# Language-model layer: embedding, ALiBi attention with null keys, mixture of experts

A Trainium2 kernel in raw Bass, and a series of changes to it. Each change is traced through the code, then its result is given.

The kernel embeds each batch row, runs causal attention for one pair of heads at a time, and ends with a gated mixture of experts. With 2048 tokens a row, D = 256, 16 heads of 64 and NN = 2, T is 16, TK 17, PG 9, NP 8 and PAIR 88. A single list, `plan`, gives every step a time; after sorting, each engine issues its own steps in that order, so pairs overlap in a software pipeline. TensorE puts its results in PSUM banks, two of which, from `M0`, are shared by nine kinds of step in turn; ScalarE and VectorE empty them, Pool does roots, sums and gathers, and the sync queue moves data. Between engines only counting semaphores order anything: a consumer waits for the producer's count, and a producer that reuses a slot waits for its last reader.

## The inputs

The reference program's inputs, by name, type and shape:

~~~text
x: int32 [2, 2048]
L0_tok_weight: float32 [256, 50257]
L0_tok_bias: float32 [256]
L0_attn_norm_g: float32 [256]
L0_attn_norm_b: float32 [256]
L0_attn_Wq: float32 [256, 1024]
L0_attn_Wkv: float32 [256, 2048]
L0_attn_q_scale: float32 [64]
L0_attn_k_scale: float32 [64]
L0_attn_null_kv: float32 [16, 4, 64]
L0_attn_Wout: float32 [1024, 256]
L0_ffn_gate_w: float32 [8, 256]
L0_ffn_lb_bias: float32 [8]
L0_ffn_w1: float32 [8, 256, 256]
L0_ffn_w2: float32 [8, 256, 256]
L0_ffn_cfc: float32 [256, 256]
L0_ffn_cproj: float32 [256, 256]
~~~

## The kernel

This version passes the check below. Parts that the changes do not touch are left out, as marked.

~~~python
import concourse.bass as bass
from concourse import mybir
from contextlib import ExitStack
def lm_tower_kernel(nc, x, table, tok_bias, norm_g, norm_b, Wq, Wkv, q_scale, k_scale, null_kv, Wout,
                    gate_w, lb_bias, w1, w2, cfc, cproj, out):
    fp32, fp16, bf16 = mybir.dt.float32, mybir.dt.float16, mybir.dt.bfloat16
    i32, u32 = mybir.dt.int32, mybir.dt.uint32
    ALU = mybir.AluOpType
    ACT = mybir.ActivationFunctionType
    AX = mybir.AxisListType
    NB, N = x.shape
    V, D = table.shape
    DH = q_scale.shape[0]
    H = Wq.shape[1] // DH
    NN = null_kv.shape[1] // 2
    E, HF = w1.shape[0], w1.shape[2]
    C = D // 128
    FC = HF // 128
    T = N // 128
    G = 4
    GW = G * 128
    NG = T // G
    NP = H // 2
    NK = N + NN
    TK = T + 1
    PG = T // 2 + 1
    EA = E + 1
    PAIRS = NB * NP
    start = 2.0 ** -0.5
    SLOPE = [start * start ** i for i in range(H)]
    QK_SCALE = 8.0
    LN_EPS = 1e-5
    NEG = -1e30
    ROWS = (64, 0)
    SPAN = (slice(0, 65), slice(0, 128))
# ... lines 36 to 40 left out
    BLKS = len(blocks)
    PAIR = 2 * BLKS
    last_block = [max(m for m in range(BLKS) if blocks[m][0] == ig) for ig in range(NG)]
    def block_of(m):
        return (m % 2, *blocks[m // 2])
# ... lines 46 to 53 left out
    UNITS = len(units)
    SLOTS = NG + 1
    last_unit = [max(n for n in range(UNITS) if units[n][0] // G == ig) for ig in range(NG)]
    WR = 512 + NN
    PB = 6
    AB = 3
    DVE_SUMS = ((NG - 1, 1),)
# ... lines 61 to 72 left out
    def at(time, kind, *which):
        plan.append((round(time, 4), len(plan), kind, which))
    def embed(b, t0, step):
        for e in range(T // 2):
            s = t0 + step * e
            at(s, "embed", b, e)
            at(s + 0.6, "root1", b, e)
            at(s + 1.8, "norm1", b, e)
            at(s + 2.4, "root2", b, e)
            at(s + 3.6, "norm2", b, e)
            for u in (2 * e, 2 * e + 1):
                at(s + 4.6 + 0.8 * (u % 2), "turn_x", b, u)
                at(s + 5.1 + 0.8 * (u % 2), "store_x", b, u)
    def project(t, t0, step):
        at(t0 - 60, "load_proj", t)
        at(t0 + 40, "load_out", t)
        for s in range(TK):
            s0 = t0 + step * s
            at(s0, "proj", t, s)
            at(s0 + 0.5, "square", t, s)
            at(s0 + 1.2, "ssq", t, s)
            at(s0 + 1.3, "inv_norm", t, s)
            at(s0 + 2.6, "unit", t, s)
            if s == 0:
                at(s0 + 2.7, "null_v", t)
            if s % 2 == 1 or s == T:
                g = s // 2
                at(s0 + 3.5, "high", t, g)
                at(s0 + 4.3, "low", t, g)
                at(s0 + 5.3, "turn", t, g)
                at(s0 + 5.8, "keep", t, g)
                at(s0 + 5.9, "copy_low", t, g)
    def maxima(t, t0, step):
        for n in range(UNITS):
            s0 = t0 + step * n
            at(s0, "scores_a", t, n)
            at(s0 + 0.6, "max", t, n)
            if n in last_unit:
                ig = last_unit.index(n)
                at(s0 + 0.9, "shift", t, ig)
                at(s0 + 1.7, "turn_shift", t, ig)
                at(s0 + 2.3, "keep_shift", t, ig)
                at(s0 + 2.4, "put_shift", t, ig)
    wout_from = [-1000.0]
    def attend(t, t0):
        for m in range(PAIR):
            at(t0 + m - 0.9 * (m % 2), "scores", t, m)
            at(t0 + m - 0.9 * (m % 2) + 0.5, "exp", t, m)
            at(t0 + m - 0.9 * (m % 2) + 1.4, "sum_p", t, m)
            at(t0 + (m | 1) + 1.9, "values", t, m)
        for ig in range(NG):
            e0 = t0 + 2 * last_block[ig] + 1
            at(e0 + 2.6, "sums", t, ig)
            at(e0 + 3.2, "divide", t, ig)
            for k in range(G):
                w0 = max(e0 + 5.3, wout_from[0] + 2)
                wout_from[0] = w0
                at(w0, "wout", t, ig, k)
                at(w0 + 0.6, "add_o", t, ig, k)
    def gate(b, t0, step):
        for e in range(T // 2):
            s = t0 + step * e
            at(s, "norm3", b, e)
            at(s + 0.8, "root3", b, e)
            at(s + 2.0, "norm_y", b, e)
            for u in (2 * e, 2 * e + 1):
                at(s + 3.0 + 0.8 * (u % 2), "turn_y", b, u)
                at(s + 3.5 + 0.8 * (u % 2), "store_y", b, u)
                at(s + 5.4 + 0.8 * (u % 2), "logits", b, u)
                at(s + 6.0 + 0.8 * (u % 2), "keep_g", b, u)
        at(t0 + step * T // 2 + 6, "sigmoid", b)
        at(t0 + step * T // 2 + 7, "route", b)
    def experts(b, t0):
        for m in range(EA * NG):
            s = t0 + 3 * m
            at(s, "first", b, m)
            at(s + 0.5, "relu", b, m)
            at(s + 1.0, "hidden", b, m)
            for k in range(2):
                at(s + 3.2 + 0.2 * k, "second", b, m, k)
                at(s + 3.8 + 0.2 * k, "add_y", b, m, k)
            if m // NG == EA - 1:
                at(s + 4.2, "store", b, m % NG)
    for u in range(T):
        at(-57 + 0.6 * u, "gather", 0, u)
    embed(0, -51, 2.2)
    at(-47, "constants")
    at(-46, "null_sum")
    at(-45, "null_root")
    at(-44, "null_unit")
    at(-43, "null_turn")
    at(-42, "null_keep")
    project(0, -45, 1.6)
    maxima(0, -20, 0.9)
    for t in range(1, PAIRS):
        project(t, PAIR * t - 70, 5.0)
        maxima(t, PAIR * t - 34, 1.85)
    for t in range(PAIRS):
        at(PAIR * t - 38 if t else -25, "tables", t)
        attend(t, PAIR * t)
    for b in range(1, NB):
        for u in range(T):
            at(PAIR * (b * NP - 4) + BLKS + 3 + 2.4 * u, "gather", b, u)
        embed(b, PAIR * (b * NP - 1) - 62, 10)
    for b in range(NB - 1):
        gate(b, PAIR * (PAIRS - 1) + 2, 4.5)
    TAIL = PAIR * PAIRS + 14
    at(PAIR * (PAIRS - 1) + 1, "load_experts")
    gate(NB - 1, TAIL + 1, 4.5)
    for b in range(NB):
        experts(b, TAIL + 3 * EA * NG * b)
    plan.sort()
    SHARED = ("proj", "sums", "turn_shift", "wout", "turn", "turn_x", "turn_y", "logits", "null_turn")
# ... lines 186 to 192 left out
    with ctx:
        def sb(name, shape, dt=fp32):
            return ctx.enter_context(nc.sbuf_tensor(name, shape, dt))
        def sem(name):
            return ctx.enter_context(nc.semaphore(name))
# ... lines 198 to 240 left out
        STK, LOW, VT = 2 * NK, 2 * NK, TK * 2 * DH
# ... lines 242 to 263 left out
        GATE = EA * (C * HF + FC * D)
# ... lines 265 to 269 left out
        ps = ctx.enter_context(nc.psum_tensor("ps", [128, 8, 512], fp32))
        def bank(b):
            return ps[:, b, :]
        def bank16(b):
            return ps[:, b, :].bitcast(fp16)
        A0, S0, O0, M0 = 0, 2, 4, 6
        c_par = sem("c_par")
        e_par = sem("e_par")
        c_pool = sem("c_pool")
        c_dve = sem("c_dve")
        null_sq_ready = sem("null_sq_ready")
        null_n_ready = sem("null_n_ready")
        null_u_ready = sem("null_u_ready")
        null_turned = sem("null_turned")
        nsq_ready = sem("nsq_ready")
        var_eps = [sem(f"var_eps{i}") for i in range(3)]
        null_ready = sem("null_ready")
        chain = sem("chain")
        idx_in = sem("idx_in")
        gathered = [sem(f"gathered{i}") for i in range(NB * T // 2)]
# ... lines 290 to 342 left out
        NPAR = 8
        RELEASE = {"proj": p_read, "sums": rl_ready, "turn_shift": aug_kept, "wout": w_added, "turn": ta_done,
                   "turn_x": xt_out, "turn_y": yt_out, "logits": lg_ready, "null_turn": null_ready}
        POOL_FIRST, POOL_ALL = [0], [0]
        def need(eng, s, n):
            if n > 0:
                eng.wait_ge(s, n)
        def shared_of(kind, *which):
            return bank(M0 + shared[(kind, which)][0] % 2)
        def shared16_of(kind, *which):
            return bank16(M0 + shared[(kind, which)][0] % 2)
        block = ctx.enter_context(nc.Block())
        @block.sync
        def _(sp):
            with nc.allow_non_contiguous_dma(reason="token numbers"):
                sp.dma_start(idx[:, :, :], x.rearrange("b (t p) -> p b t", p=128)).then_inc(idx_in, 16)
            sp.dma_start(bias_bc[:, :], tok_bias.partition_broadcast(128)).then_inc(c_par, 16)
            with nc.allow_non_contiguous_dma(reason="small parameter columns"):
                sp.dma_start(g_col[:, :], norm_g.rearrange("(c p) -> p c", p=128)).then_inc(c_par, 16)
                sp.dma_start(b_col[:, :], norm_b.rearrange("(c p) -> p c", p=128)).then_inc(c_par, 16)
            sp.dma_start(scl[:, :], q_scale.partition_broadcast(128)).then_inc(c_par, 16)
            sp.dma_start(k_scl, k_scale.partition_broadcast(128)).then_inc(c_par, 16)
            sp.dma_start(lb_bc[:, :], lb_bias.partition_broadcast(128)).then_inc(c_par, 16)
            sp.dma_start(gw[:, :, :], gate_w.rearrange("(c p) e -> p c e", p=128)).then_inc(c_par, 16)
            nkv = null_kv.rearrange("h (n t) d -> (h n) t d", t=2)
            sp.dma_start(null_k[:, :], nkv[:, 0, :]).then_inc(c_par, 16)
            nv = null_kv.rearrange("(q a) (n t) d -> n q a t d", t=2, a=2)
            wq_v = Wq.rearrange("(c p) (n m) -> p c n m", p=128, m=128)
            wkv_v = Wkv.rearrange("(c p) (z n m) -> p c z n m", p=128, m=128, z=2)
            wo_v = Wout.rearrange("(n p) d -> n p d", p=128)
            def load_proj(t):
                p, r = t % NP, t % 2
                need(sp, proj_done, TK * (t - 1))
                sp.dma_start(wqkv[:, r, :, 0:128], wq_v[:, :, p, :]).then_inc(wqkv_in[r], 16)
                sp.dma_start(wqkv[:, r, :, 128:256], wkv_v[:, :, 0, p, :]).then_inc(wqkv_in[r], 16)
                sp.dma_start(wqkv[:, r, :, 256:384], wkv_v[:, :, 1, p, :]).then_inc(wqkv_in[r], 16)
            def load_out(t):
                p, r = t % NP, t % 2
                need(sp, w_ready, T * (t - 1))
                sp.dma_start(wo[:, r, :], wo_v[p, :, :]).then_inc(wo_in[r], 16)
            def null_v(t):
                p, r = t % NP, t % 2
                sp.wait_ge(v_read, TK * t + 1)
                sp.dma_start(vt[r][0:NN, 0, :, :], nv[:, p, :, 1, :]).then_inc(nv_in[r], 16)
            def copy_low(t, g):
# ... lines 388 to 391 left out
                if g < PG - 1:
                    col = slice(256 * g, 256 * g + 256)
                    for hd in range(2):
                        sp.dma_start(low[r][DH * hd:DH * hd + DH, 0, hd, col], stk[r][0:DH, 0, hd, col]).then_inc(low_in[g], 16)
                else:
                    col = slice(N, NK)
                for hd in range(2):
                    sp.dma_start(low[r][DH * hd:DH * hd + DH, 1, hd, col], stk[r][DH:128, 1, hd, col]).then_inc(low_in[g], 16)
            def put_shift(t, ig):
                k = NG * t + ig
                sp.wait_ge(aug_kept, k + 1)
                for hd in range(2):
                    row = ROWS[hd]
                    sp.dma_start(low[t % 2][row:row + 1, 0, hd, GW * ig:GW * ig + GW],
                                 augs[G * hd:G * hd + G, k % 2, :]).then_inc(aug_in[ig], 16)
            def load_experts():
                sp.wait_ge(s_ready, PAIR * (PAIRS - 1))
                sp.wait_ge(pv_done, PAIR * (PAIRS - 1))
                sp.dma_start(w1s[:, 0:E, :, :], w1.rearrange("e (c p) f -> p e c f", p=128)).then_inc(e_par, 16)
                sp.dma_start(w2s[:, 0:E, :, :], w2.rearrange("e (c p) d -> p e c d", p=128)).then_inc(e_par, 16)
                sp.dma_start(w1s[:, E, :, :], cfc.rearrange("(c p) f -> p c f", p=128)).then_inc(e_par, 16)
                sp.dma_start(w2s[:, E, :, :], cproj.rearrange("(c p) d -> p c d", p=128)).then_inc(e_par, 16)
            def store(b, ig):
                sp.wait_ge(h2_added, 2 * (EA * NG * b + (EA - 1) * NG + ig + 1))
                sp.dma_start(out.rearrange("b (t p) d -> b p t d", p=128)[b, :, G * ig:G * ig + G, :],
                             h[:, b, G * ig:G * ig + G, :]).then_inc(stored, 16)
# ... lines 418 to 434 left out
        def _(pool):
            n = [0]
            def made(ins):
                n[0] += 1
                ins.then_inc(c_pool, 1)
                pool.wait_ge(c_pool, n[0])
            made(pool.memset(ident[:, :], 0.0))
            made(pool.affine_select(out=ident[:, :], in_=ident[:, :], compare_op=ALU.not_equal, fill=1.0, base=0,
                                    pattern=[[-1, 128]], channel_multiplier=1))
            made(pool.memset(minus_half[:, :], -0.5))
            made(pool.tensor_copy(ident16[:, :], ident[:, :]))
            POOL_FIRST[0] = n[0]
            def gather(b, u):
                pool.indirect_dma_start(h[:, b, u, :], None, table[:, :],
                                        bass.IndirectOffsetOnAxis(ap=idx[:, b, u:u + 1], axis=0),
                                        bounds_check=V - 1, oob_is_err=False).then_inc(gathered[b * T // 2 + u // 2], 16)
            def constants():
                made(pool.memset(mask_a[:, :], 0.0))
                made(pool.memset(mask_b[:, :], 0.0))
                for i in range(H):
                    made(pool.memset(slopes[:, i:i + 1], SLOPE[i]))
                    made(pool.memset(back[:, i:i + 1], -SLOPE[i] * WR))
                made(pool.affine_select(out=mask_a[:, :], in_=mask_a[:, :], compare_op=ALU.is_ge, fill=NEG, base=NN,
                                        pattern=[[-1, 128 + NN]], channel_multiplier=1))
                made(pool.affine_select(out=mask_b[:, :], in_=mask_b[:, :], compare_op=ALU.is_ge, fill=NEG, base=0,
                                        pattern=[[1, 128]], channel_multiplier=-1))
                ok = dict(allow_small_or_imprecise_dtypes=True)
                made(pool.iota(key_pos[:, :], pattern=[[128, TK]], base=-128 * (T - G), channel_multiplier=1, **ok))
                made(pool.iota(group_pos[:, :], pattern=[[GW, NG], [0, G]], base=0, channel_multiplier=0, **ok))
                pool.wait_ge(c_par, 16 * NPAR)
                made(pool.iota(iota8[:, :], pattern=[[1, E]], base=0, channel_multiplier=0, **ok))
                made(pool.iota(pos[:, :], pattern=[[1, WR]], base=0, channel_multiplier=0, **ok))
                made(pool.iota(key0[:, :, :], pattern=[[0, T], [512, SLOTS]], base=0, channel_multiplier=0, **ok))
                for it, c, k0, w, diag in units:
                    if diag:
                        made(pool.memset(key0[:, it, c:c + 1], float(k0 + w)))
                made(pool.tensor_tensor(btab[:, :, :], key_pos[:, :].unsqueeze(1).to_broadcast([128, H, TK]),
                                        slopes[:, :].unsqueeze(2).to_broadcast([128, H, TK]), ALU.mult))
                made(pool.tensor_tensor(scl[:, :], scl[:, :], k_scl, ALU.mult))
                made(pool.tensor_scalar(scl[:, :], scl[:, :], QK_SCALE, None, ALU.mult))
                POOL_ALL[0] = n[0]
                pool.tensor_tensor(null_sq[:, :], null_k[:, :], null_k[:, :], ALU.mult).then_inc(null_sq_ready, 1)
            def null_root():
                pool.wait_ge(null_n_ready, 1)
                pool.tensor_scalar(null_n[:, :], null_n[:, :], 1e-24, None, ALU.max).then_inc(null_r_ready, 1)
                pool.wait_ge(null_r_ready, 1)
                pool.tensor_tensor(null_n[:, :], null_n[:, :], minus_half[0:H * NN, 0:1], ALU.pow).then_inc(null_r_ready, 1)
            def root(k, b, e):
                n = b * T // 2 + e + 1
                us = slice(2 * e, 2 * e + 2)
                pool.wait_ge(var_ready[k], n)
                pool.tensor_scalar(var[:, k, b, us], mv[:, k, b, us, 1], LN_EPS, None, ALU.add).then_inc(var_eps[k], 1)
                pool.wait_ge(var_eps[k], n)
                pool.tensor_tensor(rstd[:, k, b, us], var[:, k, b, us], minus_half[:, 0:2], ALU.pow).then_inc(rstd_ready[k], 1)
            def inv_norm(t, s):
                n = TK * t + s
                rows, c0 = (128, 0) if s < T else (NN, 2)
                pool.wait_ge(ssq_ready, n + 1)
                pool.tensor_scalar(nsq[0:rows, s % 2, c0:4], ssq[0:rows, s % 2, c0:4], 1e-24, None, ALU.max).then_inc(nsq_ready, 1)
                pool.wait_ge(nsq_ready, n + 1)
                need(pool, qk_read, n - 1)
                pool.tensor_tensor(rnorm[0:rows, s % 2, c0:4], nsq[0:rows, s % 2, c0:4], minus_half[0:rows, c0:4], ALU.pow).then_inc(rnorm_ready, 1)
            def sum_p(t, m):
                n = PAIR * t + m
                hd, ig, jt, rows, c0 = block_of(m)
                on_dve, count = summed[n]
                if on_dve or (ig > 0 and jt == 0):
                    return
                i = 2 * (NG * t + ig) + hd
                a = acc[0:rows, i % AB, c0:GW]
                p = probs[0:rows, n % PB, 0:GW - c0]
                pool.wait_ge(exp_done, n + 1)
                need(pool, sum_pool, count - 1)
                if jt == (1 if ig else 0):
                    need(pool, l_ready, (i - AB) // 2 + 1)
                if ig == 0 and jt == 0:
                    pool.tensor_copy(a, p).then_inc(sum_pool, 1)
                else:
                    first = ig > 0 and jt == 1
                    pool.tensor_tensor(a, probs[0:rows, (n - 2) % PB, 0:GW] if first else a, p, ALU.add).then_inc(sum_pool, 1)
            for _, _, kind, which in plan:
                if kind == "sum_p":
                    sum_p(*which)
                if kind == "constants":
                    constants()
                elif kind == "gather":
                    if which == (0, 0):
                        pool.wait_ge(idx_in, 16)
                    gather(*which)
                elif kind == "null_root":
                    null_root()
                elif kind in ("root1", "root2", "root3"):
                    root(int(kind[4]) - 1, *which)
                elif kind == "inv_norm":
                    inv_norm(*which)
        @block.scalar
        def _(act):
            def null_keep():
                act.wait_ge(null_turned, 1)
                nc.scalar.activation(null_ka[:, :], shared16_of("null_turn")[:, 0:H * NN], ACT.Copy).then_inc(null_ready, 1)
            def store_x(b, u):
                src = shared_of("turn_x", b, u)
                act.wait_ge(xt_ready, T * b + u + 1)
                act.wait_ge(c_par, 16 * NPAR)
                need(act, proj_done, TK * (NP * b - 1) + u + 2)
                nc.scalar.activation(xT[:, :, NN + 128 * u:NN + 128 * u + 128], src[:, 0:C * 128].rearrange("p (c n) -> p c n", c=C), ACT.Copy)
                for c in range(C):
                    last = nc.scalar.activation(xnT[:, c, 128 * u:128 * u + 128], src[:, (C + c) * 128:(C + c + 1) * 128], ACT.Identity,
                                                bias=b_col[:, c:c + 1], scale=g_col[:, c:c + 1])
                last.then_inc(xt_out, 1)
            def square(t, s):
                n = TK * t + s
                rows, c0 = (128, 0) if s < T else (NN, 128)
                p = shared_of("proj", t, s)
                act.wait_ge(proj_done, n + 1)
                need(act, ssq_ready, n - 1)
                nc.scalar.activation(sq[0:rows, s % 2, c0:256], p[0:rows, c0:256], ACT.Square).then_inc(sq_ready, 1)
                need(act, pv_done, PAIR * (t - 1))
# ... lines 553 to 556 left out
            def high(t, g):
                act.wait_ge(qk_read, TK * t + min(2 * g + 2, TK))
                need(act, tr_done, PG * t + g - 1)
                if g < PG - 1:
# ... lines 561 to 565 left out
            def keep(t, g):
                r = t % 2
                src = shared16_of("turn", t, g)
                act.wait_ge(tr_done, PG * t + g + 1)
                need(act, s_ready, PAIR * (t - 1))
                if g < PG - 1:
# ... lines 572 to 576 left out
                if g == 0:
                    p = t % NP
                    act.wait_ge(ta_done, PG * t + 1)
                    nc.scalar.activation(stk[r][:, 1, :, 0:NN], null_ka[:, 2 * NN * p:2 * NN * (p + 1)].rearrange("p (a n) -> p a n", a=2),
                                         ACT.Copy).then_inc(nk_in, 1)
            def exp(t, m):
# ... lines 583 to 585 left out
                z = jt - G * ig + T - G
                act.wait_ge(s_ready, n + 1)
                need(act, pv_done, n - PB + 1)
                if n >= PB:
                    on_dve, count = summed[n - PB]
                    act.wait_ge(sum_dve if on_dve else sum_pool, count)
                nc.scalar.activation(probs[0:rows, n % PB, 0:w], bank(S0 + n % 2)[0:rows, 0:w], ACT.Exp,
                                     bias=btab[0:rows, hh, z:z + 1]).then_inc(exp_done, 1)
            def tables(t):
                if t == 0:
                    act.wait_ge(c_pool, POOL_ALL[0])
                need(act, a_read, 2 * UNITS * t)
                need(act, aug_ready, NG * t)
                for hd in range(2):
                    hh = 2 * (t % NP) + hd
                    slope = slopes[:, hh:hh + 1]
                    nc.scalar.activation(tab_l[:, hd, :], pos[:, 0:512], ACT.Copy, scale=slope).then_inc(tab_ready, 1)
                    nc.scalar.activation(tab_r[:, hd, :], pos[:, :], ACT.Identity, bias=back[:, hh:hh + 1], scale=slope).then_inc(tab_ready, 1)
                    nc.scalar.activation(tab_k[:, hd, :, :], key0[:, :, :], ACT.Copy, scale=slope).then_inc(tab_ready, 1)
                    nc.scalar.activation(tab_g[:, hd, :], group_pos[:, :], ACT.Copy, scale=slope).then_inc(tab_ready, 1)
            def store_y(b, u):
                act.wait_ge(yt_ready, T * b + u + 1)
                nc.scalar.activation(yT[b][:, :, 128 * u:128 * u + 128],
                                     shared_of("turn_y", b, u)[:, 0:C * 128].rearrange("p (c n) -> p c n", c=C),
                                     ACT.Copy).then_inc(yt_out, 1)
            def sigmoid(b):
                act.wait_ge(lg_ready, T * (b + 1))
                nc.scalar.activation(sig[:, :, :], lg[:, :, :], ACT.Exp, scale=-1.0).then_inc(ex_ready, 1)
            def relu_(b, m):
                n = EA * NG * b + m
                act.wait_ge(h1_ready, n + 1)
                need(act, hid_ready, n - 1)
                z = S0 + 2 * (n % 2)
                nc.scalar.activation(relu[:, n % 2, :, :], ps[:, z:z + FC, :], ACT.Relu).then_inc(relu_ready, 1)
            for _, _, kind, which in plan:
# ... lines 621 to 636 left out
                elif kind == "relu":
                    relu_(*which)
                elif kind == "null_keep":
                    null_keep()
        @block.vector
        def _(dve):
            nd = [0]
            def step(ins):
                nd[0] += 1
                ins.then_inc(chain, 1)
                return nd[0]
            def link(ins):
                dve.wait_ge(chain, step(ins))
            for i in range(2):
                link(nc.vector.memset(low[i][0:DH, :, 1, :], 0.0))
                for hd in range(2):
                    step(nc.vector.memset(low[i][ROWS[hd]:ROWS[hd] + 1, 1, hd, :], 1.0))
            step(nc.vector.memset(mx[:, :, :, :], NEG))
            step(nc.vector.memset(xT[:, :, 0:NN], 0.0))
            nc.vector.memset(ones[:, :], 1.0).then_inc(c_dve, 1)
            dve.wait_ge(c_dve, 1)
            def stats_of(k, b, e, rows):
                got = [step(nc.vector.bn_stats(stats[:, (2 * k + u) % 4, :], rows[u])) for u in range(2)]
                for u in range(2):
                    dve.wait_ge(chain, got[u])
                    last = nc.vector.bn_aggr(mv[:, k, b, 2 * e + u, :], stats[:, (2 * k + u) % 4, :])
                last.then_inc(var_ready[k], 1)
            def embed_(b, e):
                us = slice(2 * e, 2 * e + 2)
                dve.wait_ge(gathered[b * T // 2 + e], 32)
                dve.wait_ge(c_par, 16 * NPAR)
                link(nc.vector.tensor_tensor(h[:, b, us, :], h[:, b, us, :], bias_bc[:, :].unsqueeze(1).to_broadcast([128, 2, D]), ALU.add))
                stats_of(0, b, e, [h[:, b, 2 * e + u, :] for u in range(2)])
            def norm1(b, e):
                dve.wait_ge(rstd_ready[0], b * T // 2 + e + 1)
                need(dve, xt_ready, b * T + 2 * e - 2)
                for u in (2 * e, 2 * e + 1):
                    last = step(nc.vector.tensor_scalar(xs[:, u % 4, :], h[:, b, u, :], mv[:, 0, b, u, 0:1], rstd[:, 0, b, u:u + 1],
                                                        ALU.subtract, ALU.mult))
                dve.wait_ge(chain, last)
                stats_of(1, b, e, [xs[:, (2 * e + u) % 4, :] for u in range(2)])
            def norm2(b, e):
                dve.wait_ge(rstd_ready[1], b * T // 2 + e + 1)
                need(dve, xt_ready, b * T + 2 * e)
                for u in (2 * e, 2 * e + 1):
                    nc.vector.tensor_scalar(xn[:, u % 2, :], xs[:, u % 4, :], mv[:, 1, b, u, 0:1], rstd[:, 1, b, u:u + 1],
                                            ALU.subtract, ALU.mult).then_inc(x_ready, 1)
            def null_sum():
                dve.wait_ge(null_sq_ready, 1)
                nc.vector.tensor_reduce(null_n[:, :], null_sq[:, :], AX.X, ALU.add).then_inc(null_n_ready, 1)
            def null_unit():
                dve.wait_ge(null_r_ready, 2)
                dve.wait_ge(c_pool, POOL_ALL[0])
                link(nc.vector.tensor_scalar(null_k[:, :], null_k[:, :], null_n[:, 0:1], None, ALU.mult))
                link(nc.vector.tensor_tensor(null_k[:, :], null_k[:, :], scl[0:H * NN, :], ALU.mult))
                link(nc.vector.tensor_copy(null_blk[:, 1, :], null_k[:, :]))
                nc.vector.tensor_tensor(null_blk[:, 0, :], null_k[:, :], null_blk[:, 1, :], ALU.subtract).then_inc(null_u_ready, 1)
            def ssq_(t, s):
                n = TK * t + s
                rows, c0 = (128, 0) if s < T else (NN, 2)
                dve.wait_ge(sq_ready, n + 1)
                need(dve, nsq_ready, n - 1)
                nc.vector.tensor_reduce(ssq[0:rows, s % 2, c0:4], sq[0:rows, s % 2, 64 * c0:256].rearrange("p (a d) -> p a d", d=DH),
                                        AX.X, ALU.add).then_inc(ssq_ready, 1)
            def unit(t, s):
                n, g = TK * t + s, s // 2
                rows = 128 if s < T else NN
                dve.wait_ge(rnorm_ready, n + 1)
                dve.wait_ge(p_read, n + 1)
                q, k = [tqk[0:rows, g % 2, 256 * z + 128 * (s % 2):256 * z + 128 * (s % 2) + 128].rearrange("p (a d) -> p a d", d=DH)
                        for z in range(2)]
                if s < T:
                    nc.vector.tensor_tensor(q, q, rnorm[0:rows, s % 2, 0:2].unsqueeze(2).to_broadcast([rows, 2, DH]), ALU.mult)
                for hd in range(2):
                    last = nc.vector.scalar_tensor_tensor(out=k[:, hd, :], in0=k[:, hd, :], scalar=rnorm[0:rows, s % 2, 2 + hd:3 + hd],
                                                          in1=scl[0:rows, :], op0=ALU.mult, op1=ALU.mult)
                last.then_inc(qk_read, 1)
# ... lines 714 to 725 left out
            def max_(t, n):
# ... lines 727 to 732 left out
                for hd in range(2):
                    tab = tab_r[:, hd, WR - w:] if diag else tab_l[:, hd, 0:w]
                    dve.wait_ge(a_ready, 2 * (UNITS * t + n) + hd + 1)
                    nc.vector.tensor_tensor_reduce(bank(A0 + hd)[:, 0:w], bank(A0 + hd)[:, 0:w], tab, 1.0, NEG, ALU.add, ALU.max,
                                                   mx[:, hd, it, c:c + 1]).then_inc(a_read, 1)
            def shift(t, ig):
                k = NG * t + ig
# ... lines 740 to 742 left out
                dve.wait_ge(mk_ready, k + 1)
                nc.vector.tensor_reduce(rowmax[:, :, :], mk[:, :, :, :], AX.X, ALU.max).then_inc(max_ready, 1)
                dve.wait_ge(max_ready, k + 1)
                need(dve, aug_tr, k - 1)
                nc.vector.tensor_tensor(aug[:, k % 2, :, :], tab_g[:, :, its], rowmax[:, :, :], ALU.subtract).then_inc(aug_ready, 1)
            def keep_shift(t, ig):
                k = NG * t + ig
                dve.wait_ge(aug_tr, k + 1)
                if k >= 2:
                    dve.wait_ge(aug_in[(k - 2) % NG], 32 * ((k - 2) // NG + 1))
                nc.vector.tensor_copy(augs[:, k % 2, :], shared16_of("turn_shift", t, ig)[0:2 * G, 0:128]).then_inc(aug_kept, 1)
            def sum_p(t, m):
                n = PAIR * t + m
                hd, ig, jt, rows, c0 = block_of(m)
                on_dve, count = summed[n]
                if not on_dve or (ig > 0 and jt == 0):
                    return
                i = 2 * (NG * t + ig) + hd
                a = acc[0:rows, i % AB, c0:GW]
                p = probs[0:rows, n % PB, 0:GW - c0]
                dve.wait_ge(exp_done, n + 1)
                need(dve, sum_dve, count - 1)
                if jt == (1 if ig else 0):
                    need(dve, l_ready, (i - AB) // 2 + 1)
                if ig == 0 and jt == 0:
                    nc.vector.tensor_copy(a, p).then_inc(sum_dve, 1)
                else:
                    first = ig > 0 and jt == 1
                    nc.vector.tensor_tensor(a, probs[0:rows, (n - 2) % PB, 0:GW] if first else a, p, ALU.add).then_inc(sum_dve, 1)
            def divide(t, ig):
                o = NG * t + ig
                dve.wait_ge(l_ready, o + 1)
                nc.vector.reciprocal(rl[:, :], shared_of("sums", t, ig)[:, :]).then_inc(rl_ready, 1)
                dve.wait_ge(rl_ready, o + 1)
                dve.wait_ge(pv_done, PAIR * t + 2 * last_block[ig] + 2)
                need(dve, w_ready, G * (o - 1))
                nc.vector.tensor_tensor(otf[:, o % 2, :], bank(O0 + o % 2), rl[:, :], ALU.mult).then_inc(o_read, 1)
            def add_o(t, ig, k):
                n = (NG * t + ig) * G + k
                it, b = G * ig + k, t // NP
                src = shared_of("wout", t, ig, k)
                dve.wait_ge(w_ready, n + 1)
                need(dve, w_added, n - T + 1)
                nc.vector.tensor_tensor(h[:, b, it, :], src[:, 0:D], h[:, b, it, :], ALU.add).then_inc(w_added, 1)
            def norm3(b, e):
                need(dve, w_added, (b + 1) * NP * T)
                stats_of(2, b, e, [h[:, b, 2 * e + u, :] for u in range(2)])
            def norm_y(b, e):
                dve.wait_ge(rstd_ready[2], b * T // 2 + e + 1)
                dve.wait_ge(xt_ready, NB * T)
                need(dve, yt_ready, b * T + 2 * e - 2)
                for u in (2 * e, 2 * e + 1):
                    nc.vector.tensor_scalar(xs[:, u % 4, :], h[:, b, u, :], mv[:, 2, b, u, 0:1], rstd[:, 2, b, u:u + 1],
                                            ALU.subtract, ALU.mult).then_inc(y_ready, 1)
            def keep_g(b, u):
                dve.wait_ge(gate_ready, T * b + u + 1)
                need(dve, ex_ready, b)
                nc.vector.tensor_copy(lg[:, u, :], shared_of("logits", b, u)[:, 0:E]).then_inc(lg_ready, 1)
# ... lines 801 to 822 left out
            def hidden(b, m):
                n = EA * NG * b + m
                dve.wait_ge(relu_ready, n + 1)
                need(dve, h2_ready, 2 * (n - 1))
                z = S0 + 2 * (n % 2)
                nc.vector.scalar_tensor_tensor(out=hid[:, n % 2, :, :], in0=ps[:, z:z + FC, :], scalar=0.0,
                                               in1=relu[:, n % 2, :, :], op0=ALU.max, op1=ALU.mult).then_inc(hid_ready, 1)
            def add_y(b, m, k):
                n = 2 * (EA * NG * b + m) + k
                e, ig = divmod(m, NG)
                dve.wait_ge(h2_ready, n + 1)
                need(dve, h2_added, n - 2 * NG + 1)
                for s in range(2):
                    u = G * ig + 2 * k + s
                    last = nc.vector.scalar_tensor_tensor(out=h[:, b, u, :], in0=bank(A0 + n % 2)[:, s * D:s * D + D],
                                                          scalar=wmoe[:, b, u, e:e + 1], in1=h[:, b, u, :], op0=ALU.mult, op1=ALU.add)
                last.then_inc(h2_added, 1)
            for _, _, kind, which in plan:
# ... lines 841 to 867 left out
                    norm_y(*which)
                elif kind == "keep_g":
                    keep_g(*which)
                elif kind == "route":
                    route(*which)
                elif kind == "hidden":
                    hidden(*which)
                elif kind == "add_y":
                    add_y(*which)
                elif kind == "null_sum":
                    null_sum()
                elif kind == "null_unit":
                    null_unit()
        @block.tensor
        def _(pe):
            mm = nc.tensor.matmul
            tr = nc.tensor.transpose
            def shared_bank(kind, *which):
                k = shared[(kind, which)][0]
                if k >= 2:
                    before, count = shared_users[k - 2]
                    pe.wait_ge(RELEASE[before], count)
                return M0 + k % 2
            def null_turn():
                pe.wait_ge(null_u_ready, 1)
                pe.wait_ge(c_pool, POOL_ALL[0])
                k = shared_bank("null_turn")
                tr(bank16(k)[:, 0:H * NN], null_blk[:, :, :].rearrange("p a d -> p (a d)"), ident16[0:H * NN, 0:H * NN]).then_inc(null_turned, 1)
            def turn_x(b, u):
                pe.wait_ge(c_pool, POOL_FIRST[0])
                pe.wait_ge(x_ready, T * b + u + 1)
                k = shared_bank("turn_x", b, u)
                for z in range(2 * C):
                    src = xs if z < C else xn
                    last = tr(bank(k)[:, z * 128:z * 128 + 128], src[:, u % (4 if z < C else 2), (z % C) * 128:(z % C) * 128 + 128], ident[:, :])
                last.then_inc(xt_ready, 1)
            def proj(t, s):
                n, r = TK * t + s, t % 2
                if s == 0:
                    pe.wait_ge(wqkv_in[r], 48 * (t // 2 + 1))
                    pe.wait_ge(c_dve, 1)
                pe.wait_ge(xt_out, T * (t // NP) + min(s + 1, T))
                o = bank(shared_bank("proj", t, s))
                if s < T:
                    for c in range(C):
                        mm(o[:, 0:128], xnT[:, c, 128 * s:128 * s + 128], wqkv[:, r, c, 0:128], start=(c == 0), stop=(c == C - 1))
                rows = 128 if s < T else NN
                for c in range(C):
                    last = mm(o[0:rows, 128:384], xT[:, c, 128 * s:128 * s + rows], wqkv[:, r, c, 128:384], start=(c == 0), stop=(c == C - 1))
                last.then_inc(proj_done, 1)
            def turn(t, g):
                pe.wait_ge(blk_ready, PG * t + g + 1)
# ... lines 920 to 932 left out
            def scores_a(t, n):
                it, c, k0, w, diag = units[n]
                for g in range(min((it + 1) // 2, PG - 1) + 1):
                    pe.wait_ge(low_in[g], (64 if g < PG - 1 else 32) * (t + 1))
                need(pe, a_read, 2 * (UNITS * t + n))
                l = low[t % 2]
# ... lines 939 to 942 left out
            def turn_shift(t, ig):
                k = NG * t + ig
                pe.wait_ge(aug_ready, k + 1)
                z = shared_bank("turn_shift", t, ig)
                tr(bank16(z)[0:2 * G, 0:128], aug[:, k % 2, :, :].rearrange("p a u -> p (a u)"), ident16[:, :]).then_inc(aug_tr, 1)
            def scores(t, m):
# ... lines 949 to 951 left out
                if jt == 0:
# ... lines 953 to 955 left out
                    for g in range(min(2 * ig + 3, PG)):
                        pe.wait_ge(low_in[g], (64 if g < PG - 1 else 32) * (t + 1))
                    if t == 0:
                        pe.wait_ge(c_pool, POOL_ALL[0])
# ... lines 960 to 971 left out
            def values(t, m):
                hd, ig, jt, rows, c0 = block_of(m)
                n, o = PAIR * t + m, NG * t + ig
                if jt == 0:
                    pe.wait_ge(nv_in[t % 2], 16 * (t // 2 + 1))
                    pe.wait_ge(v_read, TK * t + min(G * ig + G + 1, TK))
                    need(pe, o_read, o - 1)
                pe.wait_ge(exp_done, n + 1)
                mm(bank(O0 + o % 2)[DH * hd:DH * hd + DH, c0:GW], vt[t % 2][0:rows, jt, hd, :], probs[0:rows, n % PB, 0:GW - c0],
                   start=(jt == 0), stop=(jt == G * ig + G)).then_inc(pv_done, 1)
            def sums(t, ig):
                m = 2 * last_block[ig]
                for n in (PAIR * t + m, PAIR * t + m + 1):
                    on_dve, count = summed[n]
                    pe.wait_ge(sum_dve if on_dve else sum_pool, count)
                z = shared_bank("sums", t, ig)
                for hd in range(2):
                    last = mm(bank(z)[DH * hd:DH * hd + DH, :], ones[:, :], acc[:, (2 * (NG * t + ig) + hd) % AB, :], start=True, stop=True)
                last.then_inc(l_ready, 1)
# ... lines 991 to 998 left out
            def turn_y(b, u):
                pe.wait_ge(y_ready, T * b + u + 1)
                k = shared_bank("turn_y", b, u)
                for c in range(C):
                    last = tr(bank(k)[:, c * 128:c * 128 + 128], xs[:, u % 4, c * 128:c * 128 + 128], ident[:, :])
                last.then_inc(yt_ready, 1)
            def logits(b, u):
                pe.wait_ge(yt_out, T * b + u + 1)
                k = shared_bank("logits", b, u)
                for c in range(C):
                    last = mm(bank(k)[:, 0:E], yT[b][:, c, 128 * u:128 * u + 128], gw[:, c, :], start=(c == 0), stop=(c == C - 1))
                last.then_inc(gate_ready, 1)
            def first(b, m):
                n = EA * NG * b + m
                e, ig = divmod(m, NG)
                if n == 0:
                    pe.wait_ge(e_par, 64)
                    pe.wait_ge(exp_done, PAIR * PAIRS)
                    pe.wait_ge(o_read, NG * PAIRS)
                if m == 0:
# ... lines 1019 to 1066 left out
_NAMES = ["x", "table", "tok_bias", "norm_g", "norm_b", "Wq", "Wkv", "q_scale", "k_scale", "null_kv", "Wout",
          "gate_w", "lb_bias", "w1", "w2", "cfc", "cproj"]
def kernel(x, L0_tok_weight, L0_tok_bias, L0_attn_norm_g, L0_attn_norm_b, L0_attn_Wq, L0_attn_Wkv, L0_attn_q_scale,
# ... lines 1070 to 1081 left out
    for name, v in zip(_NAMES, values):
        a = np.ascontiguousarray(v)
        arrays[f"in_{name}"] = a
        args.append(nc.dram_tensor(f"in_{name}", a.shape, mb.dt.from_np(a.dtype), kind="ExternalInput").ap())
    shape = (x.shape[0], x.shape[1], L0_tok_weight.shape[0])
    args.append(nc.dram_tensor("out_0", shape, mb.dt.float32, kind="ExternalOutput").ap())
# ... lines 1088 to 1091 left out
~~~

## The check

Each version is built for the chip and then run in the instruction-level simulator with its race detector on. The run must end, and the outputs must be finite and agree with the reference within bounds. A version can fail by a data race (a PSUM bank conflict among them), a semaphore race, a deadlock, NaN or inf, wrong values, a read of memory that it has not written, or a refusal by the build. The simulator fills memory that was never written with NaN and refuses most reads of bytes that still belong to an earlier tile.

## Change 1, to the kernel above

This one passes the check and is taken as given; a later change starts from it.

~~~diff
--- before.py
+++ after.py
@@ -102,9 +102,10 @@
                 at(s0 + 5.3, "turn", t, g)
                 at(s0 + 5.8, "keep", t, g)
                 at(s0 + 5.9, "copy_low", t, g)
-    def maxima(t, t0, step):
+    def maxima(t, t0, step, halves=None):
+        s0 = t0 - step
         for n in range(UNITS):
-            s0 = t0 + step * n
+            s0 = max(s0 + step, halves((units[n][0] + 1) // 2) if halves else s0)
             at(s0, "scores_a", t, n)
             at(s0 + 0.6, "max", t, n)
             if n in last_unit:
~~~

## Change 2, to the kernel above

~~~diff
--- before.py
+++ after.py
@@ -173,7 +173,7 @@
     for b in range(1, NB):
         for u in range(T):
             at(PAIR * (b * NP - 4) + BLKS + 3 + 2.4 * u, "gather", b, u)
-        embed(b, PAIR * (b * NP - 1) - 62, 10)
+        embed(b, PAIR * (b * NP - 2) + 50, 3.8)
     for b in range(NB - 1):
         gate(b, PAIR * (PAIRS - 1) + 2, 4.5)
     TAIL = PAIR * PAIRS + 14
@@ -536,7 +536,6 @@
                 src = shared_of("turn_x", b, u)
                 act.wait_ge(xt_ready, T * b + u + 1)
                 act.wait_ge(c_par, 16 * NPAR)
-                need(act, proj_done, TK * (NP * b - 1) + u + 2)
                 nc.scalar.activation(xT[:, :, NN + 128 * u:NN + 128 * u + 128], src[:, 0:C * 128].rearrange("p (c n) -> p c n", c=C), ACT.Copy)
                 for c in range(C):
                     last = nc.scalar.activation(xnT[:, c, 128 * u:128 * u + 128], src[:, (C + c) * 128:(C + c + 1) * 128], ACT.Identity,
~~~

The change moves `embed` of the later batches to another start and step, and drops the `proj_done` wait from `store_x`. Two things are to be checked: whether every earlier-batch `proj` that reads a block of `xT` or `xnT` has finished before `store_x` overwrites it, and whether the new places of `turn_x` in the shared-bank order leave no cycle of waits among the engines.

`store_x(b, u)` now waits for `xt_ready` and `c_par` only. It writes columns 2 + 128u to 129 + 128u of `xT`, and `proj(t, s)` reads 128s to 128s + 127. `xt_ready` comes from `turn_x(b, u)`; matmuls complete in program order, as the Trainium skill's TensorE page states, so it covers only projections queued earlier. `values` runs `jt` from 0 to `G * ig + G` for two heads, which makes `PAIR` 2(5 + 9 + 13 + 17) = 88. The last pair of batch 0 is 7: `proj(7, 12)` stands at 616 - 70 + 60 = 606. `turn_x(1, 12)` stands at 528 + 50 + 22.8 + 4.6 = 605.4, ahead of it.

So `store_x(1, 12)` is released by transposes that precede `proj(7, 12)`, and overwrites columns 1538 to 1665 with nothing to hold it until that projection has read 1536 to 1663.

`turn_x` gets its shared bank back through `xt_out`, which `store_x` raises without waiting for any projection, so the bank order closes no circle through it. The unordered write of `xT` against the read by pair 7 remains.

Verdict: it fails with a data race.

Result: the version failed with a data race.

~~~text
RaceCondition: Single-core race (core 0)
WRITE(xT) without proper synchronization with prior op READ(xT) which is PE instruction #4051, but this WRITE is only synchronized with PE instructions through #4048.
Prior Instruction I-33602 :  PE Matmult out=[dt.float32@ps_set+3712:[[4096, 128], [1, 256]]] in=[dt.float32@wqkv_set+896:[[1536, 128], [1, 256]], dt.float32@xT_set+1536:[[4100, 128], [1, 128]]] start_tensor_calc=True stop_tensor_calc=False tile_size=(128, 128) tile_position=(0, 0) 
Current Instruction I-10090 : ACT Activation wait:S[c_par]>=128 out=[dt.float32@xT_set+1538:[[4100, 128], [2050, 2], [1, 128]]] in=[dt.float32@ps_set+3072:[[4096, 128], [1, 256]], 0, 1, 0] func=ActivationFunctionType.Copy 
~~~

## Change 3, on top of change 1

~~~diff
--- before.py
+++ after.py
@@ -155,21 +155,23 @@
             if m // NG == EA - 1:
                 at(s + 4.2, "store", b, m % NG)
     for u in range(T):
-        at(-57 + 0.6 * u, "gather", 0, u)
-    embed(0, -51, 2.2)
-    at(-47, "constants")
-    at(-46, "null_sum")
-    at(-45, "null_root")
-    at(-44, "null_unit")
-    at(-43, "null_turn")
-    at(-42, "null_keep")
-    project(0, -45, 1.6)
-    maxima(0, -20, 0.9)
+        at(-35 + (0.3 * u if u < 4 else 1.3 * (u - 4) + 1.9), "gather", 0, u)
+    embed(0, -31, 2.6)
+    at(-33.2, "constants")
+    at(-27, "parameters")
+    at(-25, "null_sum")
+    at(-24.5, "null_root")
+    at(-22, "null_unit")
+    at(-20, "null_turn")
+    at(-19, "null_keep")
+    at(-24, "zeros", 1)
+    project(0, -24, 1.6)
+    maxima(0, -14.4, 1.1, lambda g: -24 + 1.6 * (2 * g + 1) + 8)
     for t in range(1, PAIRS):
         project(t, PAIR * t - 70, 5.0)
         maxima(t, PAIR * t - 34, 1.85)
     for t in range(PAIRS):
-        at(PAIR * t - 38 if t else -25, "tables", t)
+        at(PAIR * t - 38 if t else -16, "tables", t)
         attend(t, PAIR * t)
     for b in range(1, NB):
         for u in range(T):
@@ -278,6 +280,7 @@
         e_par = sem("e_par")
         c_pool = sem("c_pool")
         c_dve = sem("c_dve")
+        zeros_ready = sem("zeros_ready")
         null_sq_ready = sem("null_sq_ready")
         null_n_ready = sem("null_n_ready")
         null_u_ready = sem("null_u_ready")
@@ -445,6 +448,13 @@
             made(pool.memset(minus_half[:, :], -0.5))
             made(pool.tensor_copy(ident16[:, :], ident[:, :]))
             POOL_FIRST[0] = n[0]
+            made(pool.memset(slopes[:, 0:1], SLOPE[0]))
+            made(pool.memset(slopes[:, 1:2], SLOPE[1]))
+            have = 2
+            while have < H:
+                made(pool.tensor_scalar(slopes[:, have:2 * have], slopes[:, 0:have], 2.0 ** (-have / 2), None, ALU.mult))
+                have *= 2
+            made(pool.tensor_scalar(back[:, :], slopes[:, :], -float(WR), None, ALU.mult))
             def gather(b, u):
                 pool.indirect_dma_start(h[:, b, u, :], None, table[:, :],
                                         bass.IndirectOffsetOnAxis(ap=idx[:, b, u:u + 1], axis=0),
@@ -466,11 +476,13 @@
                 made(pool.iota(iota8[:, :], pattern=[[1, E]], base=0, channel_multiplier=0, **ok))
                 made(pool.iota(pos[:, :], pattern=[[1, WR]], base=0, channel_multiplier=0, **ok))
                 made(pool.iota(key0[:, :, :], pattern=[[0, T], [512, SLOTS]], base=0, channel_multiplier=0, **ok))
-                for it, c, k0, w, diag in units:
-                    if diag:
-                        made(pool.memset(key0[:, it, c:c + 1], float(k0 + w)))
+                for a in range(NG):
+                    made(pool.iota(key0[:, G * a:G * a + G - 1, a:a + 1], pattern=[[128, G - 1]], base=GW * a + 128 + NN, channel_multiplier=0, **ok))
+                    made(pool.iota(key0[:, G * a + G - 1:G * a + G, a + 1:a + 2], pattern=[[0, 1]], base=GW * a + GW + NN, channel_multiplier=0, **ok))
                 made(pool.tensor_tensor(btab[:, :, :], key_pos[:, :].unsqueeze(1).to_broadcast([128, H, TK]),
                                         slopes[:, :].unsqueeze(2).to_broadcast([128, H, TK]), ALU.mult))
+            def parameters():
+                pool.wait_ge(c_par, 16 * NPAR)
                 made(pool.tensor_tensor(scl[:, :], scl[:, :], k_scl, ALU.mult))
                 made(pool.tensor_scalar(scl[:, :], scl[:, :], QK_SCALE, None, ALU.mult))
                 POOL_ALL[0] = n[0]
@@ -518,6 +530,8 @@
                     sum_p(*which)
                 if kind == "constants":
                     constants()
+                elif kind == "parameters":
+                    parameters()
                 elif kind == "gather":
                     if which == (0, 0):
                         pool.wait_ge(idx_in, 16)
@@ -648,10 +662,11 @@
                 return nd[0]
             def link(ins):
                 dve.wait_ge(chain, step(ins))
-            for i in range(2):
+            def zeros(i):
                 link(nc.vector.memset(low[i][0:DH, :, 1, :], 0.0))
                 for hd in range(2):
-                    step(nc.vector.memset(low[i][ROWS[hd]:ROWS[hd] + 1, 1, hd, :], 1.0))
+                    nc.vector.memset(low[i][ROWS[hd]:ROWS[hd] + 1, 1, hd, :], 1.0).then_inc(zeros_ready, 1)
+            zeros(0)
             step(nc.vector.memset(mx[:, :, :, :], NEG))
             step(nc.vector.memset(xT[:, :, 0:NN], 0.0))
             nc.vector.memset(ones[:, :], 1.0).then_inc(c_dve, 1)
@@ -875,6 +890,8 @@
                     hidden(*which)
                 elif kind == "add_y":
                     add_y(*which)
+                elif kind == "zeros":
+                    zeros(*which)
                 elif kind == "null_sum":
                     null_sum()
                 elif kind == "null_unit":
@@ -907,6 +924,8 @@
                 if s == 0:
                     pe.wait_ge(wqkv_in[r], 48 * (t // 2 + 1))
                     pe.wait_ge(c_dve, 1)
+                    if t < 2:
+                        pe.wait_ge(zeros_ready, 2 * (t + 1))
                 pe.wait_ge(xt_out, T * (t // NP) + min(s + 1, T))
                 o = bank(shared_bank("proj", t, s))
                 if s < T:
~~~

The change retimes the prologue, splits `parameters` from `constants` and `zeros` into two calls, also fills `slopes` by doubling and `back` from `slopes`, ahead of the loop in `constants` that still writes both, and computes the diagonal `key0` entries differently. Two things are to be checked: whether `zeros_ready` orders the memsets of each `low[i]` before every later access to those bytes, and whether the new iotas write the same `key0` cells and values as the loop over `units`.

`zeros(i)` clears rows 0 to 63 of head 1 in `low[i]`, and `link` waits for that before the two memsets of 1.0. Those raise `zeros_ready` to 2 for `zeros(0)` and 4 for `zeros(1)`; `proj(0, 0)` waits for 2 and `proj(1, 0)` for 4. The score matmuls come later in that TensorE queue. `put_shift`, which rewrites row 0, waits for `aug_kept`, which follows `turn_shift` on the same queue. `copy_low` fills rows 0 to 63 of head 0 and 64 to 127 of head 1, bytes that no memset touches.

A diagonal unit reads `tab_r` from `WR - w`, so its `key0` cell must hold k0 + w, the tile's key end 128(it + 1) + 2. For it = 4a + i with i below 3 that end lies in slot a, where the first iota writes 512a + 130 + 128i. For i = 3, 514 keys exceed a 512-column bank, so slot a + 1 gets 512a + 514.

In the new times `parameters` at -27 precedes `null_sum` at -25, and `tables` at -16 precedes the first `scores_a` at -14.4, so neither wait closes a circle. `unit(0, 0)`, at -24 + 2.6 = -21.4, reads `scl` behind `null_unit` at -22, which waits on the same queue for the `POOL_ALL[0]` now taken in `parameters`.

Verdict: it passes the check.

Result: the version passed the check.

## Change 4, to the kernel above

~~~diff
--- before.py
+++ after.py
@@ -168,7 +168,7 @@
         project(t, PAIR * t - 70, 5.0)
         maxima(t, PAIR * t - 34, 1.85)
     for t in range(PAIRS):
-        at(PAIR * t - 38 if t else -25, "tables", t)
+        at(PAIR * t - 38 if t else -16, "tables", t)
         attend(t, PAIR * t)
     for b in range(1, NB):
         for u in range(T):
@@ -277,6 +277,7 @@
         e_par = sem("e_par")
         c_pool = sem("c_pool")
         c_dve = sem("c_dve")
+        zeros_ready = sem("zeros_ready")
         null_sq_ready = sem("null_sq_ready")
         null_n_ready = sem("null_n_ready")
         null_u_ready = sem("null_u_ready")
~~~

The change moves the first pair's `tables` from -25 to -16 in the plan and declares a semaphore `zeros_ready`. Two things are to be checked: whether nothing ahead of `tables` in the scalar queue waits on vector work queued behind a `max_` that needs those tables, and whether the kernel's semaphores, with `zeros_ready` among them, fit the number the core has.

`scores_a(0, 0)` stands at -20, `max(0, 0)` at -19.4 and `scores_a(0, 1)` at -20 + 0.9 = -19.1. `max_` adds `tab_r` or `tab_l`, which `tables` writes, raising `tab_ready` by 4 for each of two heads. `tables(0)` is now at -16. In the scalar queue ahead of it is `keep(0, 6)`: block s = 13 starts at -45 + 20.8 = -24.2, so `turn(0, 6)` is at -18.9 and `keep(0, 6)` at -18.4.

`keep(0, 6)` waits for `tr_done` 7, which needs `turn(0, 6)`. On TensorE that turn is queued behind `scores_a(0, 1)`, which waits for `a_read` 2. Both increments come from `max_(0, 0)`, which VectorE holds until `tab_ready` is 8. Those eight increments come from `tables(0)`, queued behind `keep(0, 6)`. The circle ScalarE, TensorE, VectorE, ScalarE is closed, with `tr_done` at 6, `a_read` at 0 and `tab_ready` at 0.

`zeros_ready` is one more of the 256 semaphores on the core, of which some are reserved. No printed line adds to it or waits for it, so it neither makes nor breaks the circle.

Verdict: it deadlocks.

Result: the version deadlocked.

~~~text
DeadlockException: Deadlock detected!
simulate(): machine quiescent with 13 timeline(s) still parked — deadlock:
  Core 0: ACT waits for PE, PE waits for DVE, DVE waits for ACT.
  Core 0: ACT is stuck at I-6383 (Activation, kernel.py:573): tr_done (Sem161) is 6 and must be >= 7. PE I-24981 (Matmult, kernel.py:928) would add 1, but comes 10 instructions after I-24970, where PE is stuck; 137 more instructions would add to it.
  Core 0: PE is stuck at I-24970 (Matmult, kernel.py:942): a_read (Sem175) is 0 and must be >= 2. DVE I-46047 (ISA, kernel.py:737) would add 1, but comes 4 instructions after I-15508, where DVE is stuck; 1407 more instructions would add to it.
[cut]
~~~
